# A change to a kernel

A Trainium2 kernel in raw Bass. Each change is traced through the code before it is run; then its result is given, and at the end why.

## The inputs

From the reference program:

~~~python
kernel_name = 'mk_decoder_postln_d1_seqx_r4_cb35d7'
~~~

The reference program's inputs, by name, type and shape:

~~~text
x: float32 [4, 1024, 256]
ctx_1024: float32 [4, 64, 256]
L0_attn_W_in: float32 [512, 256]
L0_attn_conv_w: float32 [256, 1, 5]
L0_attn_conv_b: float32 [256]
L0_attn_a_param: float32 [256]
L0_attn_W_out: float32 [256, 256]
L0_attn_ln_w: float32 [256]
L0_attn_ln_b: float32 [256]
L0_xattn_Wq: float32 [256, 256]
L0_xattn_Wk: float32 [256, 256]
L0_xattn_Wv: float32 [256, 256]
L0_xattn_gru_wih: float32 [768, 256]
L0_xattn_gru_whh: float32 [768, 256]
L0_xattn_gru_bih: float32 [768]
L0_xattn_gru_bhh: float32 [768]
L0_xattn_slot_norm_w: float32 [256]
L0_xattn_input_norm_w: float32 [256]
L0_ffn_gate_w: float32 [8, 256]
L0_ffn_expert_w: float32 [8, 256, 256]
~~~

## The kernel

This version passes the check below. Parts that the changes do not touch are left out, as marked.

~~~python
from contextlib import ExitStack
import concourse.bass as bass
from concourse import mybir
ALU = mybir.AluOpType
ACT = mybir.ActivationFunctionType
F32 = mybir.dt.float32
F32R = mybir.dt.float32r
I32 = mybir.dt.int32
AX_X = mybir.AxisListType.X
P = 128
BANK = 512
EPS_LN = 1e-5
# ... lines 13 to 18 left out
def decoder_layer(nc, x, xT, ctxT, vecs, w_inT, w_outT, wq, wkT, wvT, wihT, whhT, gateT, expertT,
# ... lines 20 to 55 left out
    with root:
# ... lines 57 to 125 left out
        score_mm, topped, exped, inverted = sem("score_mm"), sem("topped"), sem("exped"), sem("inverted")
        stack_hi, stack_lo, d_mm, d_ln, d_rd = sem("stack_hi"), sem("stack_lo"), sem("d_mm"), sem("d_ln"), sem("d_rd")
        attn_done, at_hi, at_lo = sem("attn_done"), sem("at_hi"), sem("at_lo")
# ... lines 129 to 167 left out
        sc = sb4("sc", [P, T])
# ... lines 169 to 189 left out
        PAIRS = ITERS * 2
        QU = 2 * U
        NB = 2 * J
        LAST = PAIRS - 1
# ... lines 194 to 337 left out
        with nc.Block() as block:
# ... lines 339 to 433 left out
            def _(act):
# ... lines 435 to 737 left out
                for k in range(1, LAST):
                    later = k + 2 < PAIRS
# ... lines 740 to 751 left out
                    if later:
                        squares(k, 0)
                    r_gate(k, 3)
                    if later:
# ... lines 756 to 762 left out
                    if later:
                        squares(k, 1)
                    r_gate(k, 5)
                    if later:
# ... lines 767 to 773 left out
                    if later:
                        squares(k, 2)
                    r_gate(k, 7)
                    if later:
                        ss_high(k + 2, 2)
                    n_gate(k, 7)
                    if not later:
                        act.wait_ge(d_mm, PAIRS)
                        act.wait_ge(at_lo, 2 * PAIRS)
# ... lines 783 to 852 left out
            def _(pool):
# ... lines 854 to 990 left out
                for k in range(1, LAST):
                    later = k + 2 < PAIRS
# ... lines 993 to 997 left out
                    for m in range(3):
                        difference(k, 2 * m + 2)
                        if later:
# ... lines 1001 to 1003 left out
                        if later:
# ... lines 1005 to 1023 left out
            def _(pe):
# ... lines 1025 to 1261 left out
                def unit(k, q, between=None):
# ... lines 1263 to 1281 left out
                    if q % U == 0:
                        pe.wait_ge(at_lo, 2 * k + h + 1)
# ... lines 1284 to 1427 left out
            def _(dve):
# ... lines 1429 to 1522 left out
                    dve.wait_ge(rstd_done, 1)
                    dve.wait_ge(score_mm, J)
                    dve.tensor_tensor_reduce(pair_banks(sc), psum[:, MB:MB + J, :], pair_banks(inv), scale=1.0,
                                             scalar=-3.0e38, op0=ALU.mult, op1=ALU.max,
                                             accum_out=small[:, 0:1]).then_inc(topped, 1)
                    dve.wait_ge(topped, 1)
                    dve.tensor_scalar(small[:, 1:2], small[:, 0:1], -1.0, None, ALU.mult).then_inc(topped, 1)
                def first_weights():
                    dve.wait_ge(exped, 1)
                    dve.reciprocal(small[:, 3:4], small[:, 2:3]).then_inc(inverted, 1)
                    dve.wait_ge(inverted, 1)
                    dve.tensor_scalar(stack_f[:], sc[:], small[:, 3:4], None, ALU.mult).then_inc(stack_lo, 1)
                def first_attention(h):
                    if h == 0:
                        dve.wait_ge(d_rd, 1)
                        dve.wait_ge(stack_lo, 1)
                        dve.tensor_tensor(sc[:], stack_f[:], inv[:], ALU.mult).then_inc(attn_done, 1)
                        dve.wait_ge(attn_done, 1)
                    mine, other = half(h), half(1 - h)
                    dve.tensor_copy(at[h][mine, :], sc[mine, :]).then_inc(at_hi, 1)
                    dve.wait_ge(at_hi, h + 1)
                    dve.tensor_tensor(at[h][other, :], sc[mine, :], at[h][mine, :].bitcast(F32),
                                      ALU.subtract).then_inc(at_lo, 1)
                for h in range(2):
                    mine, other = half(h), half(1 - h)
                    dve.memset(ones_h[mine, mine].bitcast(F32), 1.0).then_inc(consts_set, 1)
                    dve.memset(ones_h[mine, other].bitcast(F32), 0.0).then_inc(consts_set, 1)
                dve.wait_ge(vec_in, 16)
                add_biases()
                dve.wait_ge(consts_set, 14)
                hidden_parts()
                taps(0, 0)
                taps(0, 1)
                scan(0, 0)
                scan(0, 1)
                taps(1, 0)
                dve.wait_ge(consts_in, 80)
                residual(0)
                tap_step(1, 1, 0)
                offsets(0)
                for i in range(1, TAPS):
                    tap_step(1, 1, i)
                second(0)
                scan(1, 0)
                scan(1, 1)
                taps(2, 0)
                residual(1)
                tap_step(2, 1, 0)
                offsets(1)
                for i in range(1, TAPS):
                    tap_step(2, 1, i)
                second(1)
                scan(2, 0)
                scan(2, 1)
                taps(3, 0)
                offsets(2)
                residual(2)
                tap_step(3, 1, 0)
                offsets(3)
                for i in range(1, TAPS):
                    tap_step(3, 1, i)
                second(2)
                scan(3, 0)
                scan(3, 1)
                offsets(4)
                diagonal(0)
                diagonal(1)
                residual(3)
                offsets(5)
                second(3, 0, 1)
                first_tops()
                first_weights()
                second(3, 1, 2)
                first_attention(0)
                offsets(6)
                first_attention(1)
                def ss_low(f, m):
                    n = NB * (f - 2) + m
                    dve.wait_ge(ss_hi, n + 1)
                    dve.tensor_tensor(ssp[1][:, n % 2, :], square_sum(f, m), ssp[0][:, n % 2, :].bitcast(F32),
                                      ALU.subtract).then_inc(ss_lo, 1)
                def tops(f):
                    dve.wait_ge(rstd_done, f + 1)
                    dve.wait_ge(score_mm, J * f + J)
                    dve.tensor_tensor_reduce(pair_banks(sc), psum[:, S_B:S_B + J, :], pair_banks(inv), scale=1.0,
                                             scalar=-3.0e38, op0=ALU.mult, op1=ALU.max,
                                             accum_out=small[:, 0:1]).then_inc(topped, 1)
                    dve.wait_ge(topped, 2 * f + 1)
                    dve.tensor_scalar(small[:, 1:2], small[:, 0:1], -1.0, None, ALU.mult).then_inc(topped, 1)
                def weights(f):
                    dve.wait_ge(exped, f + 1)
                    dve.reciprocal(small[:, 3:4], small[:, 2:3]).then_inc(inverted, 1)
                    dve.wait_ge(inverted, f + 1)
                    dve.tensor_scalar(stack[0][:], sc[:], small[:, 3:4], None, ALU.mult).then_inc(stack_hi, 1)
                    dve.wait_ge(stack_hi, f)
                    dve.scalar_tensor_tensor(out=stack[1][:], in0=sc[:], scalar=small[:, 3:4],
                                             in1=stack[0][:].bitcast(F32), op0=ALU.mult,
                                             op1=ALU.subtract).then_inc(stack_lo, 1)
                def attention(f):
                    dve.wait_ge(d_rd, f + 1)
                    dve.scalar_tensor_tensor(out=sc[:], in0=sc[:], scalar=small[:, 3:4], in1=inv[:],
                                             op0=ALU.mult, op1=ALU.mult).then_inc(attn_done, 1)
                    dve.wait_ge(attn_done, f + 1)
                def spread_attention(f, h):
                    n = 2 * f + h
                    a = at[n % 3]
                    mine, other = half(h), half(1 - h)
                    if n > 2:
                        dve.wait_ge(z_mm, U * (n - 2))
                    dve.tensor_copy(a[mine, :], sc[mine, :]).then_inc(at_hi, 1)
                    dve.wait_ge(at_hi, n + 1)
                    dve.tensor_tensor(a[other, :], sc[mine, :], a[mine, :].bitcast(F32),
                                      ALU.subtract).then_inc(at_lo, 1)
                def hidden_part(k, q):
                    c, u = q % C, QU * k + q
                    dve.wait_ge(r_act, u + 1)
                    dve.wait_ge(hn_mm, u + 1)
                    dve.scalar_tensor_tensor(out=X(u), in0=psum[:, HN_B, :], scalar=col(c, V_BHH + 2), in1=X(u),
                                             op0=ALU.add, op1=ALU.mult).then_inc(t_dve, 1)
                def input_part(k, q):
                    u = QU * k + q
                    dve.wait_ge(t_dve, u + 1)
                    dve.wait_ge(xn_mm, u + 1)
                    dve.tensor_tensor(X(u), psum[:, XN_B, :], X(u), ALU.add).then_inc(t2_dve, 1)
                def candidate(k, q):
                    hidden_part(k, q)
                    input_part(k, q)
                def mix(k, q):
                    h, j, c = place(q)
                    u = QU * k + q
                    if k == LAST and q > 2:
                        dve.wait_ge(n_act, u + 1)
                        dve.tensor_tensor(DF(u), full[:, c, seq(k, h), blk(j)], X(u), ALU.subtract).then_inc(d_dve, 1)
                        dve.wait_ge(d_dve, q - 2)
                    else:
                        dve.wait_ge(d_pool, u + 1)
                    dve.wait_ge(z_act, u + 1)
                    if q == 0 and k < 2:
                        dve.wait_ge(x1_saved[k], 16 * NB)
                    dve.tensor_tensor(Z(u), Z(u), DF(u), ALU.mult).then_inc(e_dve, 1)
                    dve.wait_ge(e_dve, u + 1)
                    dve.tensor_tensor(full[:, c, seq(k, h), blk(j)], X(u), Z(u), ALU.add).then_inc(s_dve, 1)
                def high(k, m):
                    h, j = m // J, m % J
                    dve.wait_ge(s_dve, QU * k + C * (m + 1))
                    dve.tensor_copy(slots[0][:, :, seq(k, h), blk(j)],
                                    full[:, :, seq(k, h), blk(j)]).then_inc(s_hi, 1)
                def settle(k, q):
                    mix(k, q)
                    if q % C == C - 1 and k + 2 < PAIRS:
                        high(k, q // C)
                def gate_centre():
                    dve.wait_ge(g_mean, 1)
                    gm = psum[:, S_B, 0:E].rearrange("p (a n) -> p a n", a=1).broadcast_to([P, C, E])
                    dve.tensor_tensor(eyeg[:, :, P:P + E], eyeg[:, :, P:P + E], gm, ALU.subtract).then_inc(g_set, 1)
                def score(n):
                    dve.wait_ge(tile_mm, n + 1)
                    halves = psum[:, BANK_OF[n], 0:C * CW].rearrange("p (c w) -> p w c", c=C)[:, P:CW, :]
                    dve.reduce_sum(scs[:, n, :], halves, AX_X).then_inc(score_ev, 1)
                def choose(g):
                    t0, n = GROUPS[g]
                    link = Chain(dve, route, 7 * g)
                    points, r, v = scs[:, t0:t0 + n, 0:E], rt[:, 0:n, :], mx[:, 0, 0:n]
                    h1, c1 = hot(g), cum(g)
                    def each(a):
                        return a.rearrange("p (t n) -> p t n", n=1).broadcast_to([P, n, E])
# ... lines 1689 to 1765 left out
                    link(dve.scalar_tensor_tensor(out=left, in0=left, scalar=0.0, in1=a_full[:], op0=ALU.max,
                                                  op1=ALU.min))
                    link(dve.tensor_tensor(cnt, counts(NGRP - 1), region[:, 0:E], ALU.subtract))
                    link(dve.tensor_scalar(whole, cnt, float(P - 1), None, ALU.add))
                    link(dve.tensor_scalar(whole, whole, -P, None, ALU.bitwise_and))
                    link(dve.tensor_copy(tiles_e, whole))
                    link(dve.tensor_tensor(left, tiles_e, left, ALU.subtract))
                    link(dve.tensor_tensor_scan(out=ends, data0=ones_f[:, 0:E], data1=left, initial=0.0,
                                                op0=ALU.mult, op1=ALU.add))
                    link(dve.tensor_tensor(firsts, ends, tiles_e, ALU.subtract))
                    link(dve.tensor_scalar(bounds[:, 0, E:E + 1], region[:, E:E + 1], 0.0, None, ALU.add))
                    link(dve.tensor_scalar(bounds[:, 1, E:E + 1], region[:, E:E + 1], -float(P), None, ALU.add))
                    link(dve.tensor_tensor(bounds[:, 0, 0:E], region[:, 0:E], firsts, ALU.subtract))
                    link(dve.scalar_tensor_tensor(out=bounds[:, 1, 0:E], in0=cnt, scalar=-float(P), in1=region[:, 0:E],
                                                  op0=ALU.add, op1=ALU.add))
                    link(dve.tensor_tensor(rises, bounds[:, :, 1:E + 1], bounds[:, :, 0:E], ALU.subtract))
                def last_places(link):
                    both = [P, 2, NLAST, E]
                    link(dve.tensor_tensor(passed, by_tile(i_tile[:, 0:NLAST], NLAST), by_expert(ends, NLAST), ALU.is_ge))
                    link(dve.tensor_tensor(
                        climbs, passed.rearrange("p (a i) e -> p a i e", a=1).broadcast_to(both),
                        rises.rearrange("p a (i e) -> p a i e", i=1).broadcast_to(both), ALU.mult))
                    link(dve.reduce_sum(t_two, climbs, AX_X))
                    link(dve.scalar_tensor_tensor(out=t_row, in0=t_two[:, 0], scalar=bounds[:, 0, 0:1],
                                                  in1=i_tile[:, 0:NLAST], op0=ALU.add, op1=ALU.add))
                    link(dve.scalar_tensor_tensor(out=t_min, in0=t_two[:, 1], scalar=bounds[:, 1, 0:1], in1=t_row,
                                                  op0=ALU.add, op1=ALU.min))
                    dve.tensor_scalar(t_base, t_min, 1.0, None, ALU.add).then_inc(base_set, 1)
                    link(dve.reduce_sum(t_exp, passed, AX_X))
                    dve.tensor_scalar(t_off, t_exp, float(E - 1), float(D), ALU.min, ALU.mult).then_inc(more_set, 1)
                    link(dve.tensor_tensor(t_cnt, t_row, t_min, ALU.subtract))
                    link(dve.tensor_scalar(t_dup, t_cnt, i_col[:], float(SKIP), ALU.is_gt, ALU.mult))
                def statistics(i):
                    dve.wait_ge(y_mm, i + 1)
                    dve.bn_stats(st3[:, i % TG, :], expert_out(i)).then_inc(bn_done, 1)
                    dve.wait_ge(bn_done, i + 1)
                    dve.bn_aggr(mv3[:, i // TG % 2, i % TG, :], st3[:, i % TG, :]).then_inc(agg, 1)
                def ring_part(g, at_col):
                    s0 = TG * (g % 4)
                    return gat[:, s0:s0 + TG, at_col]
                def variance(p):
                    r, t = part(p)
                    g = min(p, NG - 1)
                    dve.wait_ge(agg, TG * g + t.stop)
                    dve.tensor_tensor(mv3[:, r, t, 1], mv3[:, r, t, 1], ring_part(g, D)[:, t],
                                      ALU.add).then_inc(var_done, 1)
                def out_index(g):
                    if g >= 4:
                        dve.wait_ge(out_saved[g % 4], 16 * TG * (g // 4))
                    dve.wait_ge(turn_ev, TG * (g + 1))
                    if g < NE:
                        dve.tensor_copy(oidx[:, g % 4, :], ring_part(g, D + 1).bitcast(I32)).then_inc(idx_done, 1)
                    else:
                        dve.tensor_tensor(oidx[:, g % 4, :], ring_part(g, D + 1).bitcast(I32),
                                          t_dup[:, TG * (g - NE):TG * (g - NE + 1)], ALU.add).then_inc(idx_done, 1)
                def offset(p):
                    r, t = part(p)
                    dve.wait_ge(rs_done, p + 1)
                    if p > 1:
                        dve.wait_ge(out_ready, TG * (min(p, NG - 1) - 1))
                    dve.scalar_tensor_tensor(out=nm3[:, r, t], in0=mv3[:, r, t, 0], scalar=-1.0,
                                             in1=rs3[:, r, t], op0=ALU.mult, op1=ALU.mult).then_inc(nm_done, 1)
                candidate(0, 0)
                diagonal(2)
                diagonal(3)
                lows(2)
                candidate(0, 1)
                settle(0, 0)
                lows(B - 1, 0, H2 // 2)
                candidate(0, 2)
                settle(0, 1)
                lows(B - 1, H2 // 2, H2)
                candidate(0, 3)
                settle(0, 2)
                tops(1)
                candidate(0, 4)
                weights(1)
                settle(0, 3)
                ss_low(2, 0)
                candidate(0, 5)
# ... lines 1846 to 1857 stand in the diff
                    candidate(k, 0)
                    settle(k - 1, QU - 1)
                    candidate(k, 1)
                    settle(k, 0)
# ... lines 1862 to 1867 stand in the diff
                    if later:
                        ss_low(k + 2, 0)
                    candidate(k, 4)
                    weights(k + 1)
                    settle(k, 3)
                    candidate(k, 5)
                    settle(k, 4)
# ... lines 1875 to 1892 stand in the diff
                score(2)
                settle(LAST - 1, QU - 1)
                score(3)
                hidden_part(LAST, 0)
                score(4)
                input_part(LAST, 0)
                score(5)
                score(6)
                settle(LAST, 0)
                score(7)
                hidden_part(LAST, 1)
                score(8)
                input_part(LAST, 1)
                choose(0)
                score(9)
                score(10)
                settle(LAST, 1)
                add_block(4)
                destinations(0)
                side(0)
                score(11)
                hidden_part(LAST, 2)
                score(12)
                input_part(LAST, 2)
                score(13)
                score(14)
                settle(LAST, 2)
                score(15)
                hidden_part(LAST, 3)
                score(16)
                input_part(LAST, 3)
                choose(1)
                score(17)
                score(18)
                settle(LAST, 3)
                add_block(5)
                destinations(1)
                side(1)
                score(19)
                hidden_part(LAST, 4)
                input_part(LAST, 4)
                score(20)
                score(21)
                settle(LAST, 4)
                score(22)
                score(23)
                choose(2)
                hidden_part(LAST, 5)
                input_part(LAST, 5)
                destinations(2)
                side(2)
                settle(LAST, 5)
                add_block(6)
                hidden_part(LAST, 6)
                input_part(LAST, 6)
                score(24)
                soon_table()
                score(25)
                settle(LAST, 6)
                add_half(0)
                score(26)
                hidden_part(LAST, 7)
                score(27)
                input_part(LAST, 7)
                choose(3)
                settle(LAST, 7)
                add_half(1)
                destinations(3)
                side(3)
                for n in range(28, 32):
                    score(n)
                choose(4)
                statistics(0)
                statistics(1)
                side(4)
                destinations(4)
                statistics(2)
                variance(0)
                out_index(0)
                link = Chain(dve, tab, 14)
# ... lines 1973 to 2038 left out
~~~

## The check

Each version is built for the chip and then run in the instruction-level simulator with its race detector on. The run must end, and the outputs must be finite and agree with the reference within bounds. A version can fail by a data race, a semaphore race, a deadlock, NaN or inf, wrong values, a read of memory that it has not written, or a refusal by the build. The simulator fills memory that was never written with NaN and refuses most reads of bytes that still belong to an earlier tile.

## Change 1, to the kernel above

~~~diff
--- before.py
+++ after.py
@@ -1846,12 +1846,11 @@
                 settle(0, 4)
                 ss_low(2, 1)
                 candidate(0, 6)
+                settle(0, 5)
                 attention(1)
                 spread_attention(1, 0)
-                settle(0, 5)
                 candidate(0, 7)
                 settle(0, 6)
-                spread_attention(1, 1)
                 ss_low(2, 2)
                 for k in range(1, LAST):
                     later = k + 2 < PAIRS
@@ -1862,6 +1861,7 @@
                     ss_low(k + 1, 3)
                     candidate(k, 2)
                     settle(k, 1)
+                    spread_attention(k, 1)
                     tops(k + 1)
                     candidate(k, 3)
                     settle(k, 2)
@@ -1875,18 +1875,16 @@
                     if later:
                         ss_low(k + 2, 1)
                     candidate(k, 6)
+                    settle(k, 5)
                     attention(k + 1)
-                    spread_attention(k + 1, 0)
-                    settle(k, 5)
                     if not later:
                         gate_centre()
+                    spread_attention(k + 1, 0)
                     candidate(k, 7)
-                    if later:
-                        settle(k, 6)
-                    spread_attention(k + 1, 1)
                     if not later:
+                        spread_attention(LAST, 1)
                         score(0)
-                        settle(k, 6)
+                    settle(k, 6)
                     if later:
                         ss_low(k + 2, 2)
                 score(1)
~~~

### Trace

1. The diff, all in the DVE stream.
- Hunk 1: `settle(0, 5)` moves ahead of `attention(1)`; `spread_attention(1, 1)` leaves the prologue. Touches `sc`, `at[n % 3]`, `at_hi`, `at_lo`, `z_mm`.
- Hunk 2: `spread_attention(k, 1)` is added in trip k, just before `tops(k + 1)`, which writes `sc` and `small`.
- Hunk 3: `settle(k, 5)` moves ahead of `attention(k + 1)`; `gate_centre()` now precedes `spread_attention(k + 1, 0)`; the second-half spread stays in place only for LAST; `settle(k, 6)` follows `score(0)` or `candidate(k, 7)`.

2. Counts of `at_hi` and `at_lo`. `first_attention` gives n = 0, 1. The prologue gives (1,0), n = 2. Trip 1 gives (1,1), n = 3, then (2,0), n = 4. Trip k gives 2k+1, then 2k+2. Trip LAST-1 gives 2·LAST-1, 2·LAST, then (LAST,1), 2·LAST+1. The order is still ascending with no gap, so `dve.wait_ge(at_hi, n + 1)` waits for its own copy. The total is 2·LAST+2 = 2·PAIRS, which meets `act.wait_ge(at_lo, 2 * PAIRS)`.

3. Are the values in `sc` still those of frame k when (k,1) reads them? `attention(k)` wrote `sc` in trip k-1 and waited on `attn_done`. The next printed write is `tops(k + 1)`, after the new call. The content is right in program order.

4. Can the late spread deadlock with PE? `unit(k, q)` has `if q % U == 0: pe.wait_ge(at_lo, 2 * k + h + 1)`. q runs 0 to 7 and `settle(k - 1, QU - 1)` closes the series, so QU = 8 and U = 4. Unit (k,4), h = 1, needs `at_lo` ≥ 2k+2, which (k,1) posts. Before it DVE has only needed `candidate(k, 0..2)` and `settle(k, 0..1)`, all h = 0, needing 2k+1, posted in trip k-1. `candidate(k, 4)` comes later. PE's order of units against its other matmuls is in left-out lines.

5. The slot guard `dve.wait_ge(z_mm, U * (n - 2))`. For n = 3: slot 0, `z_mm` ≥ 4, the four units of n = 0. For n = 2k+1: 4(2k-1) = 8k-4, the units through (k-1, 3). `settle(k - 1, 7)` has already waited on `z_act` ≥ 8k, so the wait lies in the past of that point. For n = 2k+2: 8k, unchanged. The overwrite of `at[n % 3]` remains guarded by that line.

6. The new neighbours on DVE. The last instruction of the spread is `dve.tensor_tensor(a[other, :], sc[mine, :], ...).then_inc(at_lo, 1)`, a read of `sc[half(1), :]`. Then `tops` runs `wait_ge(rstd_done, f + 1)`, `wait_ge(score_mm, J * f + J)` and `tensor_tensor_reduce(pair_banks(sc), ...)`, which writes `sc` on all partitions. Is this write ordered after that read?
- The earlier `tensor_copy` read of `sc` is closed by `dve.wait_ge(at_hi, n + 1)`.
- The subtract posts `at_lo` = 2k+2, and DVE never waits on `at_lo` in any printed line.
- In trip 1, `tops(2)` waits `rstd_done` ≥ 3 and `score_mm` ≥ 3J. These would carry the order only if their producers came after a wait on `at_lo` ≥ 4. PE's printed wait for 4 is in unit (1,4), half way through the trip, while DVE consumes those scores before `candidate(1, 3)`. ACT's printed `at_lo` wait is only in the last trip, for 2·PAIRS. PE's placing of the score matmuls is left out.

7. What ordered this pair before? The read sat at the end of trip k-1. Between it and `tops(k + 1)` lay `input_part` with `wait_ge(t_dve, u + 1)` and `mix` with `wait_ge(e_dve, u + 1)`, waits on later DVE instructions. Now no DVE instruction and no DVE self-wait lies between them. The Trainium skill, "VectorE: DVE Perf Modes", says an instruction that is not held may start before earlier ones finish. By its model, holding depends on start quadrants: the subtract writes `a[other, :]` and reads `sc[mine, :]`, so the reduce may happen to be held. That is a model of timing, not a semaphore edge, and the printed code supplies no edge. This is a write-after-read on `sc` in every trip from k = 1.

8. The rest. (LAST,1) is followed by `score(0)`, which writes `scs`; ACT waits `at_lo` ≥ 2·PAIRS for its later work. `settle(k, 5)` waits on `d_pool` and `z_act` of unit 5, which `candidate(k, 5)` feeds; whether ACT or POOL place those behind `attn_done` is left out. `gate_centre()` waits `g_mean` before (LAST,0) is posted; its producer is not printed, so a cycle there cannot be shown. `settle(k, 6)` still runs once per trip, after `candidate(k, 7)`, so `e_dve` and `s_dve` counts stay in order. No new operand or space appears.

9. Weighing. Counts, slots and the printed PE wait close. The unguarded pair is the `at_lo` subtract reading `sc` and the reduce in `tops(2)` overwriting it, met in trip 1, well before the possible `g_mean` cycle in the last trip. The forecast is a data race on `sc`.

Verdict before the run: it fails with a data race (chance of passing: 30 in 100).

### Result

The version failed with a data race.

~~~text
RaceCondition: Single-core race (core 0)
WRITE(sc) without proper synchronization with prior op READ(sc) which is DVE instruction #316, but this WRITE is only synchronized with DVE instructions through #315.
Prior Instruction I-6560 : DVE TensorTensor wait:S[at_hi]>=4 out=[dt.float32r@at0_set:[[1024, 64], [1, 1024]]] in=[dt.float32@sc_set+65536:[[1024, 64], [1, 1024]], dt.float32@at0_set+65536:[[1024, 64], [1, 1024]]] op=AluOpType.subtract  update:S[at_lo]++1
Current Instruction I-6563 : DVE TENSOR_TENSOR_REDUCE_MULT_MAX wait:S[score_mm]>=6 out=[dt.float32@sc_set:[[1024, 128], [1, 1024]], dt.float32@small_set:[[4, 128], [1, 1]]] in=[dt.float32@psum_set+3072:[[4096, 128], [1, 1024]], dt.float32@inv_set:[[1024, 128], [1, 1024]], -300000000000000000000000000000000000000, 1] isa_opcode=174 verify=True op_name=TENSOR_TENSOR_REDUCE_MULT_MAX rd1_en=True subdim=0 shape=CustomDveShape.TTSS imm2=0.0 row=1 perf_max=0 stateful=False 
~~~

## Trying a fix

Steps 6 and 7 found this: I-6560, DVE #316 with `at_hi` >= 4, is the subtract of (1,1), and I-6563 with `score_mm` >= 6 is the reduce of `tops(2)`, covered only through #315. The repair must supply a wait on `at_lo` >= 2 * f inside `tops`.

~~~diff
--- before.py
+++ after.py
@@ -1605,4 +1605,5 @@
                     dve.wait_ge(rstd_done, f + 1)
                     dve.wait_ge(score_mm, J * f + J)
+                    dve.wait_ge(at_lo, 2 * f)
                     dve.tensor_tensor_reduce(pair_banks(sc), psum[:, S_B:S_B + J, :], pair_banks(inv), scale=1.0,
                                              scalar=-3.0e38, op0=ALU.mult, op1=ALU.max,
~~~

Before `tops(f)` exactly 2 * f subtracts stand in the DVE stream: two for `tops(1)`, four for `tops(2)`. The wait covers both readers of `sc`, needs only earlier DVE work and so cannot deadlock, and adds no increment. `spread_attention(LAST, 1)` has no later printed write of `sc`. The remaining risk is the earlier `g_mean` wait or an order in left-out lines that the first fault hid; a pass is likelier. Chance of passing: 82 in 100.

The patched version passed the check.

The patched version passed, so the reported pair was the only fault that the check shows; it was not run on a chip. The patch cures: `tops(f)` now waits for the 2 * f increments of `at_lo` posted before it. Every move of the change stays. It gives up only the freedom to start the reduce before the subtract has ended, which a chip does not use if the skill's model below holds. The try's "must" is too strong: any wait on that count between the pair, such as one at the end of the second-half spread, would give the same edge. In the printed code no other place needs the wait. The `g_mean` order that the forecast feared, resting on left-out lines, did not deadlock.

## Why change 1 failed

The rule comes from the message: on DVE a write needs an edge, from a wait or an explicit drain, after another instruction's earlier read, on the same engine too. In the original kernel the self-waits that step 7 lists lay between the pair, on DVE instructions later than the subtract, and gave that edge.

Message and page disagree. In the Trainium skill, "VectorE: DVE Perf Modes", an instruction whose SBUF input starts in another quadrant than the last SBUF read waits for all earlier Vector work. `inv` starts in quadrant 0 and the subtract's `sc` in quadrant 2, so the reduce is held and a chip is likely unharmed. That is a model without a vendor source, and this pair is not run on a chip.

The trace in hindsight. Steps 6 and 7 decided it, naming the pair and the trip exactly.

Step 4 is false in "DVE has only needed `candidate(k, 0..2)` and `settle(k, 0..1)`": `settle(k - 1, QU - 1)` and `ss_low(k + 1, 3)`, waiting on `ss_hi`, also precede the spread.

The message settles step 6's doubt: `rstd_done` ≥ 3 and `score_mm` ≥ 6 carry no order from the subtract. Step 7's "may happen to be held" resolves, by the model, to held.

Steps 4, 6 and 8 rested on left-out PE, ACT and POOL lines. The patched version keeps `gate_centre()` before `spread_attention(k + 1, 0)` and `settle(k, 5)` before `attention(k + 1)`, and it ends, so neither deadlocks in the simulator.

To carry over. When a raw Bass reordering changes what stands between a reader of a buffer and that buffer's next writer on one engine, check that a wait or an explicit drain after the reader and before the writer still covers the read. The wait may be on the reader's own increment, on that of a later compute instruction of the same engine, or on another engine's increment that is ordered after one of these. List the self-waits that lay between the pair before the move, since they may have been the only order.
